# Attention B: value products cut into half-width pieces, row-maximum work for the first group moved into its main loop, and the value copy split into three parts

A Trainium2 kernel in raw Bass, reviewed for correctness before it was run.

## The reference

~~~python
import numpy as np
import jax
import jax.numpy as jnp
def _softmax(x, axis=-1):
    return jax.nn.softmax(x, axis=axis)
def _gelu(x):
    return jax.nn.gelu(x, approximate=True)
def _silu(x):
    return jax.nn.silu(x)
def _sigmoid(x):
    return jax.nn.sigmoid(x)
def _layernorm(x, axis=-1, eps=1e-05):
    m = jnp.mean(x, axis=axis, keepdims=True)
    v = jnp.var(x, axis=axis, keepdims=True)
    return (x - m) / jnp.sqrt(v + eps)
def _scatter_add(tgt, idx, src, axis=0):
    return tgt.at[idx].add(src)
def _segment_sum(src, seg, n):
    return jax.ops.segment_sum(src, seg, n)
kernel_name = 'mk_hybrid_d1_jaxref_r8_f2486a'
def setup_inputs(seed: int=0):
    np.random.seed(seed)
    _w = jnp.asarray
    def _L0_attn_a_setup():
        import jax, jax.numpy as jnp
        import numpy as np
        EPS = 1e-06
        def rms_norm(x, scale):
            x32 = x.astype(jnp.float32)
            mean2 = jnp.mean(jnp.square(x32), axis=-1, keepdims=True)
            return x32 * jax.lax.rsqrt(mean2 + EPS) * scale
        key = jax.random.key(seed)
        ks = jax.random.split(key, 7)
        B, S, E, H, D = (2, 256, 256, 16, 128)
        w_std = 1.0 / np.sqrt(E)
        x = jax.random.normal(ks[0], (B, S, E), jnp.float32)
        wq = jax.random.normal(ks[1], (E, H, D), jnp.float32) * w_std
        wk = jax.random.normal(ks[2], (E, H, D), jnp.float32) * w_std
        wv = jax.random.normal(ks[3], (E, H, D), jnp.float32) * w_std
        wo = jax.random.normal(ks[4], (H, D, E), jnp.float32) * (1.0 / np.sqrt(H * D))
        q_scale = jnp.ones((D,), jnp.float32)
        k_scale = jnp.ones((D,), jnp.float32)
        return {'x': x, 'wq': wq, 'wk': wk, 'wv': wv, 'wo': wo, 'q_scale': q_scale, 'k_scale': k_scale}
    _L0_attn_a_in = _L0_attn_a_setup()
    def _L0_attn_b_setup():
        import jax, jax.numpy as jnp
        import numpy as np
        N_HEAD = 16
        N_EMBED = 256
        N_BLOCK = 256
        THETA = 10000.0
        def _rope_cos_sin(n_head, head_dim):
            freqs = THETA ** (-(jnp.arange(0, head_dim, 2, dtype=jnp.float32) / head_dim))
            t = jnp.arange(n_head, dtype=jnp.float32)
            ang = jnp.outer(t, freqs)
            return (jnp.cos(ang)[None, :, None, :], jnp.sin(ang)[None, :, None, :])
        def _apply_rope(x, cos, sin):
            B, H, T, hd = x.shape
            xp = x.reshape(B, H, T, hd // 2, 2)
            a, b = (xp[..., 0], xp[..., 1])
            out = jnp.stack([a * cos - b * sin, a * sin + b * cos], axis=-1)
            return out.reshape(B, H, T, hd)
        key = jax.random.key(seed)
        ks = jax.random.split(key, 5)
        E = N_EMBED
        x = jax.random.normal(ks[0], (2, 256, E), dtype=jnp.float32)
        s = 1.0 / np.sqrt(E)
        w_attn = jax.random.normal(ks[1], (E, 3 * E), dtype=jnp.float32) * s
        b_attn = jnp.zeros((3 * E,), dtype=jnp.float32)
        w_proj = jax.random.normal(ks[2], (E, E), dtype=jnp.float32) * s
        b_proj = jnp.zeros((E,), dtype=jnp.float32)
        return {'x': x, 'w_attn': w_attn, 'b_attn': b_attn, 'w_proj': w_proj, 'b_proj': b_proj}
    _L0_attn_b_in = _L0_attn_b_setup()
    def _L0_ffn_setup():
        import jax, jax.numpy as jnp
        import numpy as np
        DIM = 256
        INTER = 176
        N_EXPERTS = 16
        TOP_K = 2
        N_SHARED = 2
        SHARED_INTER = N_SHARED * INTER
        def _swiglu(t, wa, wb, wo):
            h = jax.nn.silu(t @ wa.T) * (t @ wb.T)
            return h @ wo.T
        key = jax.random.key(seed)
        ks = jax.random.split(key, 9)
        s = 0.02
        return {'x': jax.random.normal(ks[0], (4, 256, DIM), dtype=jnp.float32), 'gate_w': jax.random.normal(ks[1], (N_EXPERTS, DIM), dtype=jnp.float32) * s, 'w1': jax.random.normal(ks[2], (N_EXPERTS, INTER, DIM), dtype=jnp.float32) * s, 'w2': jax.random.normal(ks[3], (N_EXPERTS, DIM, INTER), dtype=jnp.float32) * s, 'w3': jax.random.normal(ks[4], (N_EXPERTS, INTER, DIM), dtype=jnp.float32) * s, 'sw1': jax.random.normal(ks[5], (SHARED_INTER, DIM), dtype=jnp.float32) * s, 'sw2': jax.random.normal(ks[6], (DIM, SHARED_INTER), dtype=jnp.float32) * s, 'sw3': jax.random.normal(ks[7], (SHARED_INTER, DIM), dtype=jnp.float32) * s}
    _L0_ffn_in = _L0_ffn_setup()
    _d = {'L0_attn_a_x': _L0_attn_a_in['x'], 'L0_attn_a_wq': _L0_attn_a_in['wq'], 'L0_attn_a_wk': _L0_attn_a_in['wk'], 'L0_attn_a_wv': _L0_attn_a_in['wv'], 'L0_attn_a_wo': _L0_attn_a_in['wo'], 'L0_attn_a_q_scale': _L0_attn_a_in['q_scale'], 'L0_attn_a_k_scale': _L0_attn_a_in['k_scale'], 'L0_attn_b_w_attn': _L0_attn_b_in['w_attn'], 'L0_attn_b_b_attn': _L0_attn_b_in['b_attn'], 'L0_attn_b_w_proj': _L0_attn_b_in['w_proj'], 'L0_attn_b_b_proj': _L0_attn_b_in['b_proj'], 'L0_ffn_gate_w': _L0_ffn_in['gate_w'], 'L0_ffn_w1': _L0_ffn_in['w1'], 'L0_ffn_w2': _L0_ffn_in['w2'], 'L0_ffn_w3': _L0_ffn_in['w3'], 'L0_ffn_sw1': _L0_ffn_in['sw1'], 'L0_ffn_sw2': _L0_ffn_in['sw2'], 'L0_ffn_sw3': _L0_ffn_in['sw3']}
    _x0 = _d['L0_attn_a_x']
    _d['L0_attn_a_x'] = jax.random.normal(jax.random.fold_in(jax.random.key(seed), 1), (1, 1024, 256), dtype=_x0.dtype)
    del _x0
    return _d
def reference(L0_attn_a_x, L0_attn_a_wq, L0_attn_a_wk, L0_attn_a_wv, L0_attn_a_wo, L0_attn_a_q_scale, L0_attn_a_k_scale, L0_attn_b_w_attn, L0_attn_b_b_attn, L0_attn_b_w_proj, L0_attn_b_b_proj, L0_ffn_gate_w, L0_ffn_w1, L0_ffn_w2, L0_ffn_w3, L0_ffn_sw1, L0_ffn_sw2, L0_ffn_sw3):
    def _L0_attn_a_ref(x, wq, wk, wv, wo, q_scale, k_scale):
        import jax, jax.numpy as jnp
        import numpy as np
        EPS = 1e-06
        def rms_norm(x, scale):
            x32 = x.astype(jnp.float32)
            mean2 = jnp.mean(jnp.square(x32), axis=-1, keepdims=True)
            return x32 * jax.lax.rsqrt(mean2 + EPS) * scale
        q = jnp.einsum('bse,ehd->bshd', x, wq)
        k = jnp.einsum('bse,ehd->bshd', x, wk)
        v = jnp.einsum('bse,ehd->bshd', x, wv)
        qn = rms_norm(q, q_scale)
        kn = rms_norm(k, k_scale)
        scores = jnp.einsum('bqhd,bkhd->bhqk', qn, kn)
        attn = jax.nn.softmax(scores, axis=-1)
        out = jnp.einsum('bhqk,bkhd->bqhd', attn, v)
        return jnp.einsum('bqhd,hde->bqe', out, wo)
    def _L0_attn_b_ref(x, w_attn, b_attn, w_proj, b_proj):
        import jax, jax.numpy as jnp
        import numpy as np
        N_HEAD = 16
        N_EMBED = 256
        N_BLOCK = 256
        THETA = 10000.0
        def _rope_cos_sin(n_head, head_dim):
            freqs = THETA ** (-(jnp.arange(0, head_dim, 2, dtype=jnp.float32) / head_dim))
            t = jnp.arange(n_head, dtype=jnp.float32)
            ang = jnp.outer(t, freqs)
            return (jnp.cos(ang)[None, :, None, :], jnp.sin(ang)[None, :, None, :])
        def _apply_rope(x, cos, sin):
            B, H, T, hd = x.shape
            xp = x.reshape(B, H, T, hd // 2, 2)
            a, b = (xp[..., 0], xp[..., 1])
            out = jnp.stack([a * cos - b * sin, a * sin + b * cos], axis=-1)
            return out.reshape(B, H, T, hd)
        B, T, E = x.shape
        H = N_HEAD
        hd = E // H
        qkv = x @ w_attn + b_attn
        q, k, v = jnp.split(qkv, 3, axis=-1)
        q = q.reshape(B, T, H, hd).transpose(0, 2, 1, 3)
        k = k.reshape(B, T, H, hd).transpose(0, 2, 1, 3)
        v = v.reshape(B, T, H, hd).transpose(0, 2, 1, 3)
        cos, sin = _rope_cos_sin(H, hd)
        q = _apply_rope(q, cos, sin)
        k = _apply_rope(k, cos, sin)
        scores = jnp.einsum('bhtd,bhsd->bhts', q, k)
        causal = jnp.tril(jnp.ones((T, T), dtype=bool))
        scores = jnp.where(causal[None, None], scores, jnp.float32(-jnp.inf))
        attn = jax.nn.softmax(scores, axis=-1) * E ** (-0.5)
        o = jnp.einsum('bhts,bhsd->bhtd', attn, v)
        o = o.transpose(0, 2, 1, 3).reshape(B, T, E)
        return o @ w_proj + b_proj
    def _L0_ffn_ref(x, gate_w, w1, w2, w3, sw1, sw2, sw3):
        import jax, jax.numpy as jnp
        import numpy as np
        DIM = 256
        INTER = 176
        N_EXPERTS = 16
        TOP_K = 2
        N_SHARED = 2
        SHARED_INTER = N_SHARED * INTER
        def _swiglu(t, wa, wb, wo):
            h = jax.nn.silu(t @ wa.T) * (t @ wb.T)
            return h @ wo.T
        shape = x.shape
        t = x.reshape(-1, DIM)
        scores = jax.nn.softmax(t @ gate_w.T, axis=-1)
        weights, indices = jax.lax.top_k(scores, TOP_K)
        y = jnp.zeros_like(t)
        for e in range(N_EXPERTS):
            w_e = jnp.sum(jnp.where(indices == e, weights, 0.0), axis=-1)
            y = y + _swiglu(t, w1[e], w3[e], w2[e]) * w_e[:, None]
        z = _swiglu(t, sw1, sw3, sw2)
        return (y + z).reshape(shape)
    x = L0_attn_a_x
    x = x + _L0_attn_a_ref(_layernorm(x, axis=-1), L0_attn_a_wq, L0_attn_a_wk, L0_attn_a_wv, L0_attn_a_wo, L0_attn_a_q_scale, L0_attn_a_k_scale)
    x = x + _L0_ffn_ref(_layernorm(x, axis=-1), L0_ffn_gate_w, L0_ffn_w1, L0_ffn_w2, L0_ffn_w3, L0_ffn_sw1, L0_ffn_sw2, L0_ffn_sw3)
    x = x + _L0_attn_b_ref(_layernorm(x, axis=-1), L0_attn_b_w_attn, L0_attn_b_b_attn, L0_attn_b_w_proj, L0_attn_b_b_proj)
    x = x + _L0_ffn_ref(_layernorm(x, axis=-1), L0_ffn_gate_w, L0_ffn_w1, L0_ffn_w2, L0_ffn_w3, L0_ffn_sw1, L0_ffn_sw2, L0_ffn_sw3)
    return x
_drawn_inputs = setup_inputs
def setup_inputs(seed=0):
    import zlib
    import numpy as np
    out = dict(_drawn_inputs(seed))
    spreads = {'L0_attn_a_q_scale': (1.0, 0.2),
     'L0_attn_a_k_scale': (1.0, 0.2),
     'L0_attn_b_b_attn': (0.0, 0.8),
     'L0_attn_b_b_proj': (0.0, 0.1)}
    factors = {'L0_ffn_gate_w': 8.0,
     'L0_ffn_w1': 8.0,
     'L0_ffn_w2': 8.0,
     'L0_ffn_w3': 8.0,
     'L0_ffn_sw1': 3.005,
     'L0_ffn_sw2': 2.726,
     'L0_ffn_sw3': 4.414}
    for name, (base, spread) in spreads.items():
        noise = np.random.default_rng([zlib.crc32(name.encode()), seed]).standard_normal(out[name].shape)
        drawn = base * np.exp(spread * noise) if base else spread * noise
        out[name] = jnp.asarray(drawn.astype(out[name].dtype))
    for name, factor in factors.items():
        out[name] = (out[name] * factor).astype(out[name].dtype)
    return out
~~~

## The kernel before

This version passed the check below.

Parts that the change does not touch are left out, as marked.

~~~python
from contextlib import ExitStack
import numpy as np
import concourse.bass as bass
from concourse import mybir
F32 = mybir.dt.float32
F32R = mybir.dt.float32r
BF16 = mybir.dt.bfloat16
I32 = mybir.dt.int32
ALU = mybir.AluOpType
ACT = mybir.ActivationFunctionType
AX = mybir.AxisListType
ds = bass.ds
P = 128
N = 1024
E = 256
NT = N // P
NE = E // P
HA, DA = 16, 128
HB, DB = 16, 16
EXPERTS, INTER = 16, 176
BLOCKS = (2 * N + EXPERTS * (P - 1)) // P
F = 2 * INTER
F3 = F - 2 * P
LN_EPS = 1e-5
RMS_EPS = 1e-6
MASKED = -1e30
# ... lines 27 to 35 left out
def after(eng, sem, value):
    if isinstance(value, int) and value <= 0:
        return
    eng.wait_ge(sem, value)
def own_slot(eng, met):
    eng.sem_inc(met, 1)
def f32(ap):
# ... lines 43 to 125 left out
def attention_a(nc, scope, m, w_qkv, w_o, q_scale, k_scale):
# ... lines 127 to 189 left out
    PAIRS = HA // 2
# ... lines 191 to 198 left out
    with nc.Block() as block:
        @block.sync
        def _(sp):
# ... lines 202 to 209 left out
            with sp.Fori(1, PAIRS) as i:
                for c in range(2):
                    sp.wait_ge(w_split, i * 2 + (c - 1))
                    sp.dma_start(w_raw[c][:, :, :],
                                 w_qkv[ds(i * 2 + c, 1)].rearrange("a p e c -> (a p) e c")).then_inc(w_in[c], 16)
            sp.wait_ge(xs_cleared, 16)
        @block.gpsimd
        def _(pool):
            def split_w(h, c):
                pool.wait_ge(w_in[c], (h // 2 if isinstance(h, int) else h[0]) * 16 + 16)
                after(pool, qkv_mm, (h if isinstance(h, int) else h[1]) * 8)
                own_slot(pool, met)
# ... lines 222 to 283 left out
        def _(act):
# ... lines 285 to 310 left out
            def pt_out(g, t):
                J = t // 2
# ... lines 313 to 318 left out
            def o_out(J, j):
                act.wait_ge(pv_mm, J * 2 + 2)
                after(act, op_mm, J - 3)
                nc.scalar.activation(ot_hi[:, 2 * P * j:2 * P * (j + 1)], pv_ps[:, 0:2 * P], ACT.Copy)\
# ... lines 323 to 357 left out
        def _(dve):
# ... lines 359 to 371 left out
            def qk_out(p, c, b):
                for r in range(2):
                    dve.wait_ge(qk_hi_out, p * 4 + (2 * b + r + 1))
                    cols = slice(512 * b, 512 * (b + 1))
                    nc.vector.scalar_tensor_tensor(
                        out=qk_lo[c][:, r, cols], in0=t_ps[r][:, :, :].rearrange("p a b -> p (a b)"),
                        scalar=scales[:, r:r + 1], in1=f32(qk_hi[c][:, r, cols]),
                        op0=ALU.mult, op1=ALU.subtract).then_inc(qk_lo_out, 1)
            def max_of(g, q):
                dve.wait_ge(s_mm, g + 1)
                after(dve, s_exp, g - 1)
# ... lines 383 to 448 left out
        def _(pe):
# ... lines 450 to 491 left out
            def pv_half(J, j, a, c):
# ... lines 493 to 497 left out
                for k in range(4):
                    kb = 4 * a + k
                    last = three(nc, pv_ps[:, 0:2 * P], v_hi[c][:, kb, :], v_lo[c][:, kb, :],
                                 pt_hi[j % 2][:, kb, :], pt_lo[j % 2][:, kb, :], kb == 0, kb == NT - 1)
                last.then_inc(pv_mm, 1)
            pv_head = [0]
            def project(h, j):
# ... lines 505 to 556 left out
def mixture(nc, scope, tag, m, w13, w2a, w2b, shared, more=(), store=None):
# ... lines 558 to 578 left out
    G = [P, NT, EXPERTS]
# ... lines 580 to 621 left out
    EARLY = 5
# ... lines 623 to 633 left out
    with nc.Block() as block:
        @block.sync
        def _(sp):
            def load(b, c):
                src = m.xs[ds(b, 1)].rearrange("a p c -> (a p) c")
                sp.dma_start(xg[c][:, :], src).then_inc(xg_in[c], 16)
            def save(b, c):
                c %= 2
# ... lines 642 to 691 left out
        def _(act):
# ... lines 693 to 717 left out
            def y_of(b, c):
                c %= 2
                act.wait_ge(b_y, b + 1)
                if not (isinstance(b, int) and b < 2):
                    act.wait_ge(b_stored[c], stored_before(b, c))
                nc.scalar.activation(y_b[c][:, :], y_ps[c][:, 0:E], ACT.Copy).then_inc(b_y_out, 1)
            def stored_before(b, c):
                return 16 * (b // 2) if isinstance(b, int) else (b - c) * 8
            xt_out(0, 0)
            xt_out(1, 1)
# ... lines 728 to 739 left out
            y_of(b + 1, (b + 1) % 2)
            for t in range(EARLY, NT):
                shared_tile(t)
        @block.vector
        def _(dve):
            chain = Chain(dve, chain_sem)
            V = nc.vector
            dve.wait_ge(logits, 1)
            lg = x_ps[0][:, 0:NT * EXPERTS].rearrange("p (t e) -> p t e", e=EXPERTS)
            chain(V.tensor_reduce(key[:, :], lg, AX.X, ALU.max))
            V.tensor_tensor(shifted[:, :, :], lg, bc(key[:, :]), ALU.subtract).then_inc(less_max, 1)
            dve.wait_ge(exped, 1)
# ... lines 752 to 755 left out
            def choose(scores, i):
                chain(V.tensor_reduce(top[i][:, :], scores[:, :, :], AX.X, ALU.max))
                chain(V.tensor_tensor(hit[:, :, :], scores[:, :, :], bc(top[i][:, :]), ALU.is_equal))
                chain(V.tensor_tensor(hit[:, :, :], hit[:, :, :],
                                      rank[:, :].unsqueeze(1).broadcast_to(G), ALU.mult))
                chain(V.tensor_reduce(key[:, :], hit[:, :, :], AX.X, ALU.max))
                chain(V.tensor_tensor(pick[i][:, :, :], hit[:, :, :], bc(key[:, :]), ALU.is_equal))
            choose(prob, 0)
# ... lines 764 to 782 left out
            for i in range(2):
                chain(V.tensor_tensor(hit[:, :, :], prob[:, :, :], pick[i][:, :, :], ALU.mult))
                chain(V.tensor_reduce(slot[i][:, :], hit[:, :, :], AX.X, ALU.add))
                last = V.tensor_copy(slot_i[i][:, :], slot[i][:, :])
                if i == 0:
                    chain(last)
# ... lines 789 to 803 left out
            def shared_add(t):
                dve.wait_ge(y_mm, t + 1)
                V.tensor_tensor(m.x[:, t, :], m.x[:, t, :], y_ps[t % 2][:, 0:E], ALU.add).then_inc(y_out, 1)
            for t in range(EARLY):
                shared_tile(t)
                if t:
                    shared_add(t - 1)
            shared_add(EARLY - 1)
            if "vector" in more:
                more["vector"](dve)
# ... lines 814 to 833 left out
            ht_of(BLOCKS - 1, (BLOCKS - 1) % 2)
            for t in range(EARLY, NT):
                shared_tile(t)
                if t > EARLY:
                    shared_add(t - 1)
            shared_add(NT - 1)
# ... lines 840 to 849 left out
        def _(pe):
# ... lines 851 to 856 left out
            def count():
                pe.wait_ge(chosen_set, 1)
                out = x_ps[1]
                W = NT * EXPERTS
# ... lines 861 to 870 left out
            def shared_up(t):
                rows = slice(t * P, (t + 1) * P)
                if t == EARLY:
                    pe.wait_ge(b_hid, BLOCKS)
                for i, free, done in ((0, silu_out, a_mm), (1, h_out, b_mm)):
# ... lines 876 to 881 left out
            def shared_ht(t):
                pe.wait_ge(h_out, t + 1)
                after(pe, h_lo_out, t)
                if t == EARLY:
                    pe.wait_ge(b_ht_out, BLOCKS)
                for k in range(3):
# ... lines 888 to 890 left out
            def shared_down(t):
                pe.wait_ge(h_lo_out, t + 1)
                after(pe, y_out, t - 1)
                if t == EARLY:
                    pe.wait_ge(b_y_out, BLOCKS)
                q = t % 2
                for k in range(3):
                    r = P if k < 2 else F3
                    last = three(nc, y_ps[q][:, 0:E], ht_hi[q][0:r, k, :], ht_lo[q][0:r, k, :],
                                 shared.hi2[0:r, k, :], shared.lo2[0:r, k, :], k == 0, k == 2)
                last.then_inc(y_mm, 1)
            def shared_tiles(t0, t1, between):
# ... lines 903 to 909 left out
                shared_down(t1 - 1)
            shared_tiles(0, EARLY, count)
            def expert_of(b):
                return pe.value_load(owner_i[0:1, b:b + 1] if isinstance(b, int) else owner_i[0:1, ds(b, 1)],
                                     min_val=0, max_val=EXPERTS - 1)
            def x_t(b, c):
                pe.wait_ge(xg_in[c], 16 * (b // 4) + 16 if isinstance(b, int) else (b - c) * 4 + 16)
                after(pe, b_xt_out, b - 1)
                for e in range(NE):
                    last = nc.tensor.transpose(x_ps[c % 2][:, e * P:(e + 1) * P], xg[c][:, e * P:(e + 1) * P], m.ident[:, :])
                last.then_inc(b_xt, 1)
            def up(b, c):
# ... lines 922 to 925 left out
                for k in range(NE):
                    w = w13_sb[:, ds(e, 1), k, :].rearrange("p a c -> p (a c)")
                    last = nc.tensor.matmul(u_ps[c][:, 0:2 * INTER], xt[c][:, k, :], w, start=k == 0, stop=k == NE - 1)
                last.then_inc(b_up, 1)
# ... lines 930 to 936 left out
            def down(b, c):
# ... lines 938 to 941 left out
                for k in range(2):
                    w = w2_sb[:, ds(e, 1), k, :].rearrange("p a c -> p (a c)")
                    last = nc.tensor.matmul(y_ps[c][:, 0:E], ht_b[c][:, k, :], w, start=k == 0, stop=k == 1)
                last.then_inc(b_y, 1)
            pe.wait_ge(owners_set, 1)
            pe.wait_ge(w_in, 16 * 6)
            pe.wait_ge(h_lo_out, EARLY)
            pe.wait_ge(y_out, EARLY)
            x_t(0, 0)
            x_t(1, 1)
# ... lines 952 to 967 left out
            down(b + 1, (b + 1) % 2)
            shared_tiles(EARLY, NT, lambda: None)
def attention_b(nc, scope, m, w, w_proj, b_proj):
    mk = m.inner(scope, "b")
    S = 6 * DB
    VW = 32
    GH = 4
    v_ext = mk.sb("v_ext", [P, NT, HB, VW])
    qst = mk.sb("qst", [P, HB, N], BF16)
    kst = mk.sb("kst", [P, HB, N], BF16)
    o_sb = mk.sb("o_sb", [P, NT, E])
    QS = "hmlhmh"
    KS = "hhhmml"
    with ExitStack() as inner:
        pk = m.inner(inner, "bp")
        NB = 3
# ... lines 984 to 993 left out
        def qk_of(t):
            return qk_ps[t % 2][:, :].rearrange("p (r h d) -> p r h d", r=2, d=DB)
        with nc.Block() as block:
            @block.gpsimd
            def _(pool):
# ... lines 999 to 1001 left out
                for b in range(NB):
                    for i in range(GH):
                        sel = stack[b][:, 1, :, S // DB, :].rearrange("p (g h) (k j) -> p h j g k", h=GH, j=GH)
                        nc.gpsimd.memset(sel[:, i, i, :, 0:3], 1.0)
                nc.gpsimd.memset(v_ext[:, :, :, DB:DB + 1], 1.0)
                nc.gpsimd.memset(v_ext[:, :, :, DB + 1:VW], 0.0).then_inc(v_set, 1)
                for t in range(NT):
                    s = stack[t % NB]
# ... lines 1010 to 1016 left out
            def _(act):
# ... lines 1018 to 1022 left out
                for t in range(NT + 2):
# ... lines 1024 to 1029 left out
                    if t < NT:
                        act.wait_ge(resid, t + 1)
                        nc.scalar.activation(stack[t % NB][:, :, :, 4, :], res[t % 2][:, :, :, :], ACT.Copy)\
                            .then_inc(mid, 1)
                        nc.scalar.activation(v_ext[:, t, :, 0:DB],
                                             v_ps[t % 2][:, 0:E].rearrange("p (h d) -> p h d", d=DB), ACT.Copy)\
                            .then_inc(v_out, 1)
# ... lines 1037 to 1065 left out
            def _(pe):
                def project(t):
                    after(pe, resid, t - 1)
                    after(pe, v_out, t - 1)
                    rows = slice(t * P, (t + 1) * P)
                    for bank, cols in ((qk_ps[t % 2][:, :], slice(0, 2 * E)),
                                       (v_ps[t % 2][:, 0:E], slice(2 * E, 3 * E))):
                        for e in range(NE):
                            three(nc, bank, m.xnt_hi[:, e, rows], m.xnt_lo[:, e, rows],
# ... lines 1075 to 1078 left out
                def transpose_stacks(t):
                    pe.wait_ge(stacked, t + 1)
                    pe.wait_ge(high_copied, t + 1)
                    for k in range(4):
                        after(pe, q_stored if k < 2 else k_stored, t * 2 - 1 + k % 2)
                        for i in range(8):
                            last = nc.tensor.transpose(
# ... lines 1086 to 1089 left out
                for t in range(NT + 2):
                    if t < NT:
                        project(t)
                    if t >= 2:
                        transpose_stacks(t - 2)
    with ExitStack() as inner:
        ak = m.inner(inner, "ba")
        HALF = NT // 2
        C = N // 2
        vg = ak.sb("vg", [P, NT, GH * VW])
        pt = [[ak.sb(f"pt{j}{i}", [P, N]) for i in range(GH)] for j in range(2)]
        neg = [ak.sb(f"neg{k}", [P, NT, GH]) for k in range(2)]
        rest = ak.sb("rest", [P, HALF, GH])
        parts = [ak.sb(f"parts{k}", [P, HALF, VW], BF16) for k in range(2)]
        parts_t = ak.sb("parts_t", [P, C], BF16)
        ot = [ak.sb(f"ot{i}", [P, C]) for i in range(2)]
        rsum = ak.sb("rsum", [P, HALF, GH])
        max_ps = [ak.ps(f"max_ps{i}", [P, 512]) for i in range(2)]
        st_ps = [ak.ps(f"st_ps{i}", [P, N]) for i in range(2)]
        pv_ps = ak.ps("pv_ps", [P, 512])
        mix_ps = ak.ps("mix_ps", [P, 512])
        met, parts_zero, vg_ready = ak.sem("met"), ak.sem("parts_zero"), ak.sem("vg_ready")
        max_mm = ak.sem("max_mm")
        max_out = ak.sem("max_out")
        parts_set = ak.sem("parts_set")
        parts_mm = ak.sem("parts_mm")
        parts_out = ak.sem("parts_out")
        folded = ak.sem("folded")
        st_mm = ak.sem("st_mm")
        st_exp = ak.sem("st_exp")
        pv_mm = ak.sem("pv_mm")
        ot_out = ak.sem("ot_out")
        ob_t = ak.sem("ob_t")
        o_out = ak.sem("o_out")
        rs, chain_sem = ak.sem("rs"), ak.sem("chain")
        GROUPS = HB // GH
        def units_of(t, c0, c1):
            per = min(GH, C // (c1 - c0))
            return [(t, range(i, i + per), c0, c1) for i in range(0, GH, per)]
        max_units = [u for t in range(HALF) for u in units_of(t, 0, (t + 1) * P)]
        MA = len(max_units)
        for t in range(HALF, NT):
            max_units += units_of(t, 0, C) + units_of(t, C, (t + 1) * P)
        MU = len(max_units)
        assert MU % 2 == 0
        def tile_of(c, kb, offset):
            return (kb, min(C, (c + 1) * C - kb * P), offset)
        slots2 = []
        for c in range(2):
            for kb in range(0, (c + 1) * HALF, 2):
                first = tile_of(c, kb, 0)
                slots2.append((c, [first, tile_of(c, kb + 1, first[1])]))
        SL = len(slots2)
        FIRST = [j for j in range(SL) if j == 0 or slots2[j][0] != slots2[j - 1][0]]
        LAST = [FIRST[1] - 1, SL - 1]
        PU = SL * GH
        assert SL % 2 == 0
        def max_steps(u):
            return range(MU * u // PU, MU * (u + 1) // PU)
        def of_heads(tensor, g, i, rows, c0, c1):
            return tensor[rows, g * GH + i, c0:c1] if isinstance(g, int) else \
                tensor[rows, ds(g * GH + i, 1), c0:c1].rearrange("p a c -> p (a c)")
        def over_groups(eng, group):
            group(0)
            with eng.Fori(1, GROUPS - 1) as g:
                group(g)
            group(GROUPS - 1)
        def last_group(g):
            return isinstance(g, int) and g == GROUPS - 1
        with nc.Block() as block:
            @block.gpsimd
            def _(pool):
                for k in range(2):
                    last = nc.gpsimd.memset(parts[k][:, :, :], 0.0)
                last.then_inc(parts_zero, 1)
                def group(g):
                    after(pool, pv_mm, g * 2 * SL)
                    src = v_ext[:, :, g * GH:(g + 1) * GH, :] if isinstance(g, int) else v_ext[:, :, ds(g * GH, GH), :]
                    own_slot(pool, met)
                    nc.gpsimd.tensor_copy(vg[:, :, :].rearrange("p t (h d) -> p t h d", d=VW), src)\
                        .then_inc(vg_ready, 1)
                over_groups(pool, group)
            @block.scalar
            def _(act):
                def copy_parts(n):
                    act.wait_ge(parts_mm, n + 1)
                    after(act, folded, n)
                    nc.scalar.activation(parts_t[S:P, :], mix_ps[S:P, :], ACT.Copy).then_inc(parts_out, 1)
                def exp_of(g, u):
                    j, i = u // GH, u % GH
                    act.wait_ge(st_mm, g * PU + u + 1)
                    after(act, pv_mm, (g * SL + j - 1) * 2)
                    w = sum(w for _, w, _ in slots2[j][1])
                    nc.scalar.activation(pt[j % 2][i][:, 0:w], st_ps[u % 2][:, 0:w], ACT.Exp).then_inc(st_exp, 1)
                def out_t(g, c):
                    act.wait_ge(pv_mm, (g * SL + LAST[c] + 1) * 2)
                    after(act, ob_t, g * 2 + (c - 1))
                    nc.scalar.activation(ot[c][:, :], pv_ps[:, :], ACT.Copy).then_inc(ot_out, 1)
                def group(g):
                    for u in range(PU):
                        exp_of(g, u)
                        if u == 2:
                            copy_parts(g * 2 + 1)
                        if u == 3 and not (isinstance(g, int) and g == 0):
                            out_t(g - 1, 1)
                        if u == 10 and not last_group(g):
                            copy_parts(g * 2 + 2)
                        if u == 13:
                            out_t(g, 0)
                copy_parts(0)
                over_groups(act, group)
                out_t(GROUPS - 1, 1)
            @block.vector
            def _(dve):
                chain = Chain(dve, chain_sem)
                def max_of(g, k):
                    t, heads, c0, c1 = max_units[k]
                    w = c1 - c0
                    dve.wait_ge(max_mm, g * MU + k + 1)
                    nc.vector.tensor_reduce(
                        neg[c0 // C][:, t, heads[0]:heads[-1] + 1],
                        max_ps[k % 2][:, 0:len(heads) * w].rearrange("p (h c) -> p h c", c=w),
                        AX.X, ALU.max, negate=True).then_inc(max_out, 1)
                    if k == MA - 1:
                        split_max(g, 0)
                    if k == MU - 1:
                        split_max(g, 1)
                def split_max(g, c):
                    tiles = slice(c * HALF, (c + 1) * HALF)
                    dve.wait_ge(max_out, g * MU + (MU if c else MA))
                    after(dve, parts_mm, g * 2 + (c - 1))
                    chain.begin(g * 7 + 3 * c)
                    if c:
                        chain(nc.vector.tensor_tensor(neg[0][:, tiles, :], neg[0][:, tiles, :],
                                                      neg[1][:, tiles, :], ALU.min))
                    high, mid, low = (parts[c][:, :, k * GH:(k + 1) * GH] for k in range(3))
                    chain(nc.vector.tensor_copy(high, neg[0][:, tiles, :]))
                    chain(nc.vector.tensor_tensor(rest[:, :, :], neg[0][:, tiles, :], high, ALU.subtract))
                    chain(nc.vector.tensor_copy(mid, rest[:, :, :]))
                    nc.vector.tensor_tensor(low, rest[:, :, :], mid, ALU.subtract).then_inc(parts_set, 1)
                def fold(g, c):
                    dve.wait_ge(parts_out, g * 2 + c + 1)
                    cols = slice(c * C, (c + 1) * C)
                    dst = qst[S:P, g * GH:(g + 1) * GH, cols] if isinstance(g, int) else \
                        qst[S:P, ds(g * GH, GH), cols]
                    nc.vector.tensor_copy(dst, parts_t[S:P, :].unsqueeze(1).broadcast_to([P - S, GH, C]))\
                        .then_inc(folded, 1)
                def finish(g, c):
                    dve.wait_ge(ob_t, g * 2 + c + 1)
                    got = mix_ps[:, :].rearrange("p (t h d) -> p t h d", h=GH, d=VW)
                    after(dve, o_out, g * 2 + c)
                    nc.vector.reciprocal(rsum[:, :, :], got[:, :, :, DB]).then_inc(rs, 1)
                    dve.wait_ge(rs, g * 2 + c + 1)
                    tiles = slice(c * HALF, (c + 1) * HALF)
                    dst = o_sb[:, tiles, g * GH * DB:(g + 1) * GH * DB] if isinstance(g, int) else \
                        o_sb[:, tiles, ds(g * (GH * DB), GH * DB)]
                    nc.vector.scalar_tensor_tensor(
                        out=dst.rearrange("p t (h d) -> p t h d", d=DB), in0=got[:, :, :, 0:DB],
                        scalar=float(E) ** -0.5, in1=rsum[:, :, :].unsqueeze(3).broadcast_to([P, HALF, GH, DB]),
                        op0=ALU.mult, op1=ALU.mult).then_inc(o_out, 1)
                def group(g):
                    for u in range(PU):
                        if not last_group(g):
                            for k in max_steps(u):
                                max_of(g + 1, k)
                        if u == 4:
                            fold(g, 1)
                        if u == 7 and not (isinstance(g, int) and g == 0):
                            finish(g - 1, 1)
                        if u == 12 and not last_group(g):
                            fold(g + 1, 0)
                        if u == 17:
                            finish(g, 0)
                dve.wait_ge(parts_zero, 1)
                for k in range(MU):
                    max_of(0, k)
                    if k == MA + 8:
                        fold(0, 0)
                over_groups(dve, group)
                finish(GROUPS - 1, 1)
            @block.tensor
            def _(pe):
                def max_scores(g, k):
                    t, heads, c0, c1 = max_units[k]
                    w = c1 - c0
                    after(pe, max_out, g * MU + k - 1)
                    for n, i in enumerate(heads):
                        out = max_ps[k % 2][:, n * w:(n + 1) * w]
                        masked = c1 > t * P
                        last = nc.tensor.matmul(out, of_heads(qst, g, i, slice(0, S), t * P, (t + 1) * P),
                                                of_heads(kst, g, i, slice(0, S), c0, c1),
                                                start=True, stop=not masked)
                        if masked:
                            last = nc.tensor.matmul(out[:, w - P:w], m.ident_bf[:, :], m.mask[:, :],
                                                    start=False, stop=True)
                    last.then_inc(max_mm, 1)
                def mix_free(uses_parts, uses_out):
                    after(pe, parts_out, uses_parts)
                    after(pe, o_out, uses_out)
                def parts_tr(g, c, outs):
                    pe.wait_ge(parts_set, g * 2 + c + 1)
                    mix_free(g * 2 + c, outs)
                    for t in range(HALF):
                        last = nc.tensor.matmul(mix_ps[S:P, t * P:(t + 1) * P], parts[c][:, t, :], m.ident_bf[:, :],
                                                start=True, stop=True)
                    last.then_inc(parts_mm, 1)
                def scores_t(g, u):
                    j, i = u // GH, u % GH
                    c, tiles = slots2[j]
                    after(pe, st_exp, g * PU + u - 1)
                    if i == 0 and j in FIRST:
                        pe.wait_ge(folded, g * 2 + c + 1)
                    for kb, w, offset in tiles:
                        out = st_ps[u % 2][:, offset:offset + w]
                        masked = kb >= c * HALF
                        last = nc.tensor.matmul(out, of_heads(kst, g, i, slice(0, P), kb * P, (kb + 1) * P),
                                                of_heads(qst, g, i, slice(0, P), (c + 1) * C - w, (c + 1) * C),
                                                start=True, stop=not masked)
                        if masked:
                            last = nc.tensor.matmul(out[:, 0:P], m.ident_bf[:, :], m.mask_t[:, :],
                                                    start=False, stop=True)
                    last.then_inc(st_mm, 1)
                def times_v(g, j, a):
                    c, tiles = slots2[j]
                    kb, w, offset = tiles[a]
                    pe.wait_ge(st_exp, g * PU + (j + 1) * GH)
                    if j in FIRST and a == 0:
                        after(pe, ot_out, g * 2 + c)
                    if j == 0 and a == 0:
                        pe.wait_ge(vg_ready, g + 1)
                    for i in range(GH):
                        last = nc.tensor.matmul(pv_ps[VW * i:VW * (i + 1), C - w:C], vg[:, kb, VW * i:VW * (i + 1)],
                                                pt[j % 2][i][:, offset:offset + w], start=kb == 0,
                                                stop=j in LAST and a == 1, skip_group_check=True)
                    last.then_inc(pv_mm, 1)
                def back(g, c, outs):
                    pe.wait_ge(ot_out, g * 2 + c + 1)
                    mix_free(outs, g * 2 + c)
                    for t in range(HALF):
                        last = nc.tensor.transpose(mix_ps[:, t * P:(t + 1) * P], ot[c][:, t * P:(t + 1) * P],
                                                   m.ident[:, :])
                    last.then_inc(ob_t, 1)
                def group(g):
                    first = isinstance(g, int) and g == 0
                    for u in range(PU):
                        scores_t(g, u)
                        if not last_group(g):
                            for k in max_steps(u):
                                max_scores(g + 1, k)
                        if u < 2 and not first:
                            times_v(g - 1, SL - 1, u)
                        if u > GH and u % 2:
                            times_v(g, u // GH - 1, u % GH // 2)
                        if u == 1:
                            parts_tr(g, 1, g * 2 - 1)
                        if u == 5 and not first:
                            back(g - 1, 1, g * 2 + 2)
                        if u == 9 and not last_group(g):
                            parts_tr(g + 1, 0, g * 2)
                        if u == 15:
                            back(g, 0, g * 2 + (2 if last_group(g) else 3))
                for k in range(MU):
                    max_scores(0, k)
                    if k == MA + 4:
                        parts_tr(0, 0, 0)
                over_groups(pe, group)
                for a in range(2):
                    times_v(GROUPS - 1, SL - 1, a)
                back(GROUPS - 1, 1, 2 * GROUPS)
    with ExitStack() as inner:
        ok = m.inner(inner, "bo")
        w_raw, w_hi, w_lo = ok.sb("w_raw", [P, NE, E]), ok.sb("w_hi", [P, NE, E], F32R), ok.sb("w_lo", [P, NE, E], F32R)
        bias = ok.sb("bias", [P, E])
        w_in, hi_set, w_split = ok.sem("w_in"), ok.sem("hi_set"), ok.sem("w_split")
        ot_hi, ot_lo = ok.sb("ot_hi", [P, NE, N], F32R), ok.sb("ot_lo", [P, NE, N], F32R)
        o_ps = [ok.ps(f"o_ps{i}", [P, NE, 2 * P]) for i in range(4)]
        y_ps = [ok.ps(f"y_ps{i}", [P, 512]) for i in range(2)]
        biased, o_t, hi_out, lo_out, y_mm, y_out = (ok.sem("biased"), ok.sem("o_t"), ok.sem("hi_out"), ok.sem("lo_out"),
                                                    ok.sem("y_mm"), ok.sem("y_out"))
        with nc.Block() as block:
            @block.sync
            def _(sp):
                sp.dma_start(w_raw[:, :, :], w_proj).then_inc(w_in, 16)
                sp.dma_start(bias[:, :], b_proj.broadcast_to([P, E])).then_inc(w_in, 16)
            @block.scalar
            def _(act):
                act.wait_ge(w_in, 32)
                nc.scalar.activation(w_hi[:, :, :], w_raw[:, :, :], ACT.Copy).then_inc(hi_set, 1)
                for u in range(4):
# ... lines 1379 to 1382 left out
            def _(dve):
# ... lines 1384 to 1389 left out
                for u in range(4):
                    dve.wait_ge(hi_out, u + 1)
                    cols = slice(2 * P * u, 2 * P * (u + 1))
                    nc.vector.tensor_tensor(ot_lo[:, :, cols], o_ps[u][:, :, :], f32(ot_hi[:, :, cols]),
                                            ALU.subtract).then_inc(lo_out, 1)
# ... lines 1395 to 1399 left out
            def _(pe):
# ... lines 1401 to 1407 left out
                for t in range(NT):
                    pe.wait_ge(lo_out, t // 2 + 1)
                    after(pe, y_out, t - 1)
                    rows = slice(t * P, (t + 1) * P)
                    for e in range(NE):
                        last = three(nc, y_ps[t % 2][:, 0:E], ot_hi[:, e, rows], ot_lo[:, e, rows],
                                     w_hi[:, e, :], w_lo[:, e, :], e == 0, e == NE - 1)
                    last.then_inc(y_mm, 1)
class SharedExpert:
# ... lines 1417 to 1420 left out
    def steps(self, nc, m, gate, s13, s2a, s2b):
# ... lines 1422 to 1426 left out
        def load(sp):
            for (raw, _, _), src in zip(parts, (s13, s2a, s2b)):
                sp.dma_start(raw, src).then_inc(loaded, 16)
            sp.dma_start(self.gate[:, :, :], gate).then_inc(loaded, 16)
        def high(act):
# ... lines 1432 to 1434 left out
        def low(dve):
            dve.wait_ge(hi_set, 3)
            for raw, hi, lo in parts:
                nc.vector.tensor_tensor(lo, raw, f32(hi), ALU.subtract).then_inc(lo_set, 1)
        return {"sync": load, "scalar": high, "vector": low}
class AttentionWeights:
    def __init__(self, m):
# ... lines 1442 to 1444 left out
    def steps(self, nc, m, ones, w_attn, b_attn, rope):
# ... lines 1446 to 1456 left out
        def rotate(pool):
            pool.wait_ge(loaded, 16 * 3)
            done = 0
            for rows, n, w in ((P, NE, raw[:, :, 0:2 * E]), (1, 1, raw_bias[:, 0:2 * E].unsqueeze(1))):
                w = w.rearrange("p n (r c) -> p n r c", r=2)
                sines = by_sin[0:rows, 0:n, :, :]
                def table(k):
                    return turn[0:rows, k, :].unsqueeze(1).unsqueeze(1).broadcast_to([rows, n, 2, E])
                for e in range(n):
                    for k in range(2):
# ... lines 1467 to 1484 left out
        def low(dve):
            dve.wait_ge(hi_set, len(pairs))
            for whole, hi, lo in pairs:
                nc.vector.tensor_tensor(lo, whole, f32(hi), ALU.subtract).then_inc(lo_set, 1)
        return {"sync": load, "pool": rotate, "scalar": high, "vector": low}
class Memory:
    def __init__(self, nc, scope, tag):
        self.nc, self.scope, self.tag = nc, scope, tag
    def inner(self, scope, tag):
        return Memory(self.nc, scope, tag)
    def sb(self, name, shape, dt=F32):
        return self.scope.enter_context(self.nc.sbuf_tensor(f"{self.tag}_{name}", shape, dt))
    def ps(self, name, shape, dt=F32):
        return self.scope.enter_context(self.nc.psum_tensor(f"{self.tag}_{name}", shape, dt))
    def sem(self, name):
        return self.nc.alloc_semaphore(f"{self.tag}_{name}")
def program(nc, x, w_qkv, w_o, q_scale, k_scale, w_attn, b_attn, rope, w_proj, b_proj, gate, w13, w2a, w2b,
            s13, s2a, s2b, out):
    with ExitStack() as ctx:
# ... lines 1504 to 1514 left out
        m.xs = nc.dram_tensor("sorted_rows", (BLOCKS, P, E), F32, kind="Internal").ap()
        m.ys = nc.dram_tensor("sorted_results", (BLOCKS, P, E), F32, kind="Internal").ap()
# ... lines 1517 to 1552 left out
def rope_table():
# ... lines 1554 to 1556 left out
    sin = np.stack([-np.sin(angle), np.sin(angle)], axis=-1)
    return np.stack([cos.reshape(-1), sin.reshape(-1)]).astype(np.float32)[None]
def kernel(**inputs):
    import concourse.bacc as bacc
    from concourse.bass_utils import run_bass_kernel_spmd
    def part(name):
        return np.asarray(inputs[name])
    def tiles(a):
        return np.ascontiguousarray(a.reshape(-1, P, *a.shape[1:]).swapaxes(0, 1))
    qkv = np.concatenate([part(f"L0_attn_a_w{c}") for c in "qkv"], axis=2)
    qkv = qkv.reshape(NE, P, HA, 3 * DA).transpose(2, 1, 0, 3)
# ... lines 1568 to 1572 left out
    arrays = {
        "x": tiles(part("L0_attn_a_x")[0]),
        "w_qkv": np.ascontiguousarray(qkv),
        "w_o": np.ascontiguousarray(part("L0_attn_a_wo").transpose(1, 0, 2)),
        "q_scale": part("L0_attn_a_q_scale")[:, None],
        "k_scale": part("L0_attn_a_k_scale")[:, None],
        "w_attn": tiles(part("L0_attn_b_w_attn")),
        "b_attn": part("L0_attn_b_b_attn")[None],
        "rope": rope_table(),
        "w_proj": tiles(part("L0_attn_b_w_proj")),
        "b_proj": part("L0_attn_b_b_proj")[None],
        "gate": tiles(part("L0_ffn_gate_w").T),
        "w13": np.ascontiguousarray(w13),
        "w2a": np.ascontiguousarray(w2[0:P]),
        "w2b": np.ascontiguousarray(w2[P:INTER]),
        "s13": tiles(s13.T),
        "s2a": tiles(s2[0:2 * P]),
        "s2b": np.ascontiguousarray(s2[2 * P:F]),
    }
    nc = bacc.Bacc("TRN2", target_bir_lowering=False, num_devices=1)
    aps = [nc.dram_tensor(f"in_{name}", a.shape, F32, kind="ExternalInput").ap() for name, a in arrays.items()]
    out = nc.dram_tensor("out", (P, NT, E), F32, kind="ExternalOutput").ap()
    program(nc, *aps, out)
    r = run_bass_kernel_spmd(nc, [{f"in_{name}": a for name, a in arrays.items()}], core_ids=[0])
    return r.results[0]["out"].transpose(1, 0, 2).reshape(1, N, E)
~~~

## The change

The change evens out the TensorE stream of the second attention. Each probability-times-value step becomes four half-width pieces per slot, one issued beside each score unit with a lag of five units. The second half of group 0's row maxima moves out of the prologue and is computed beside group 0's first score units. The GpSimd copy of the values is split into three tile ranges, so that the next group's early tiles can be refilled while the current group still uses the late ones.

~~~diff
--- before.py
+++ after.py
@@ -1107,8 +1107,9 @@
         max_ps = [ak.ps(f"max_ps{i}", [P, 512]) for i in range(2)]
         st_ps = [ak.ps(f"st_ps{i}", [P, N]) for i in range(2)]
         pv_ps = ak.ps("pv_ps", [P, 512])
         mix_ps = ak.ps("mix_ps", [P, 512])
+        V_PARTS = [(slice(0, 4), 3), (slice(4, 6), 4), (slice(6, 8), 5)]
         met, parts_zero, vg_ready = ak.sem("met"), ak.sem("parts_zero"), ak.sem("vg_ready")
         max_mm = ak.sem("max_mm")
         max_out = ak.sem("max_out")
         parts_set = ak.sem("parts_set")
@@ -1143,10 +1144,24 @@
         FIRST = [j for j in range(SL) if j == 0 or slots2[j][0] != slots2[j - 1][0]]
         LAST = [FIRST[1] - 1, SL - 1]
         PU = SL * GH
         assert SL % 2 == 0
-        def max_steps(u):
-            return range(MU * u // PU, MU * (u + 1) // PU)
+        PIECES = 4
+        LAG = GH + 1
+        EARLY = FIRST[1] * GH
+        def max_steps(g, u):
+            if isinstance(g, int) and g == 0:
+                n, k = EARLY - 2, MU - MA
+                if u < n:
+                    return [(0, MA + i) for i in range(k * u // n, k * (u + 1) // n)]
+                n = PU - EARLY
+                u = max(u, EARLY) - EARLY if u >= EARLY else -1
+                return [(1, i) for i in range(MU * u // n, MU * (u + 1) // n)] if u >= 0 else []
+            if last_group(g):
+                return []
+            return [(g + 1, i) for i in range(MU * u // PU, MU * (u + 1) // PU)]
+        def at(g, first, others):
+            return first if isinstance(g, int) and g == 0 else others
         def of_heads(tensor, g, i, rows, c0, c1):
             return tensor[rows, g * GH + i, c0:c1] if isinstance(g, int) else \
                 tensor[rows, ds(g * GH + i, 1), c0:c1].rearrange("p a c -> p (a c)")
         def over_groups(eng, group):
@@ -1162,13 +1177,15 @@
                 for k in range(2):
                     last = nc.gpsimd.memset(parts[k][:, :, :], 0.0)
                 last.then_inc(parts_zero, 1)
                 def group(g):
-                    after(pool, pv_mm, g * 2 * SL)
-                    src = v_ext[:, :, g * GH:(g + 1) * GH, :] if isinstance(g, int) else v_ext[:, :, ds(g * GH, GH), :]
-                    own_slot(pool, met)
-                    nc.gpsimd.tensor_copy(vg[:, :, :].rearrange("p t (h d) -> p t h d", d=VW), src)\
-                        .then_inc(vg_ready, 1)
+                    for tiles, slot in V_PARTS:
+                        after(pool, pv_mm, (g * SL + (slot + 1 - SL)) * PIECES)
+                        src = v_ext[:, tiles, g * GH:(g + 1) * GH, :] if isinstance(g, int) else \
+                            v_ext[:, tiles, ds(g * GH, GH), :]
+                        own_slot(pool, met)
+                        nc.gpsimd.tensor_copy(vg[:, tiles, :].rearrange("p t (h d) -> p t h d", d=VW), src)\
+                            .then_inc(vg_ready, 1)
                 over_groups(pool, group)
             @block.scalar
             def _(act):
                 def copy_parts(n):
@@ -1177,25 +1194,25 @@
                     nc.scalar.activation(parts_t[S:P, :], mix_ps[S:P, :], ACT.Copy).then_inc(parts_out, 1)
                 def exp_of(g, u):
                     j, i = u // GH, u % GH
                     act.wait_ge(st_mm, g * PU + u + 1)
-                    after(act, pv_mm, (g * SL + j - 1) * 2)
+                    after(act, pv_mm, (g * SL + (j - 1)) * PIECES)
                     w = sum(w for _, w, _ in slots2[j][1])
                     nc.scalar.activation(pt[j % 2][i][:, 0:w], st_ps[u % 2][:, 0:w], ACT.Exp).then_inc(st_exp, 1)
                 def out_t(g, c):
-                    act.wait_ge(pv_mm, (g * SL + LAST[c] + 1) * 2)
+                    act.wait_ge(pv_mm, (g * SL + (LAST[c] + 1)) * PIECES)
                     after(act, ob_t, g * 2 + (c - 1))
                     nc.scalar.activation(ot[c][:, :], pv_ps[:, :], ACT.Copy).then_inc(ot_out, 1)
                 def group(g):
                     for u in range(PU):
                         exp_of(g, u)
-                        if u == 2:
+                        if u == at(g, 7, 2):
                             copy_parts(g * 2 + 1)
-                        if u == 3 and not (isinstance(g, int) and g == 0):
+                        if u == LAG - 1 and not (isinstance(g, int) and g == 0):
                             out_t(g - 1, 1)
-                        if u == 10 and not last_group(g):
+                        if u == at(g, 15, 10) and not last_group(g):
                             copy_parts(g * 2 + 2)
-                        if u == 13:
+                        if u == FIRST[1] * GH + LAG - 1:
                             out_t(g, 0)
                 copy_parts(0)
                 over_groups(act, group)
                 out_t(GROUPS - 1, 1)
@@ -1248,24 +1265,22 @@
                         scalar=float(E) ** -0.5, in1=rsum[:, :, :].unsqueeze(3).broadcast_to([P, HALF, GH, DB]),
                         op0=ALU.mult, op1=ALU.mult).then_inc(o_out, 1)
                 def group(g):
                     for u in range(PU):
-                        if not last_group(g):
-                            for k in max_steps(u):
-                                max_of(g + 1, k)
-                        if u == 4:
+                        for of, k in max_steps(g, u):
+                            max_of(of, k)
+                        if u == at(g, 7, 4):
                             fold(g, 1)
-                        if u == 7 and not (isinstance(g, int) and g == 0):
+                        if u == 8 and not (isinstance(g, int) and g == 0):
                             finish(g - 1, 1)
-                        if u == 12 and not last_group(g):
+                        if u == at(g, 16, 12) and not last_group(g):
                             fold(g + 1, 0)
-                        if u == 17:
+                        if u == 18:
                             finish(g, 0)
                 dve.wait_ge(parts_zero, 1)
-                for k in range(MU):
+                for k in range(MA):
                     max_of(0, k)
-                    if k == MA + 8:
-                        fold(0, 0)
+                fold(0, 0)
                 over_groups(dve, group)
                 finish(GROUPS - 1, 1)
             @block.tensor
             def _(pe):
@@ -1308,19 +1323,21 @@
                         if masked:
                             last = nc.tensor.matmul(out[:, 0:P], m.ident_bf[:, :], m.mask_t[:, :],
                                                     start=False, stop=True)
                     last.then_inc(st_mm, 1)
-                def times_v(g, j, a):
+                def times_v(g, n):
+                    j, a, half = n // PIECES, n % PIECES // 2, n % 2
                     c, tiles = slots2[j]
                     kb, w, offset = tiles[a]
+                    x, y = w // 2 * half, w // 2 * (half + 1)
                     pe.wait_ge(st_exp, g * PU + (j + 1) * GH)
-                    if j in FIRST and a == 0:
+                    if j in FIRST and n % PIECES == 0:
                         after(pe, ot_out, g * 2 + c)
-                    if j == 0 and a == 0:
-                        pe.wait_ge(vg_ready, g + 1)
+                    pe.wait_ge(vg_ready, g * 3 + (1 + (kb >= 4) + (kb >= 6)))
                     for i in range(GH):
-                        last = nc.tensor.matmul(pv_ps[VW * i:VW * (i + 1), C - w:C], vg[:, kb, VW * i:VW * (i + 1)],
-                                                pt[j % 2][i][:, offset:offset + w], start=kb == 0,
+                        last = nc.tensor.matmul(pv_ps[VW * i:VW * (i + 1), C - w + x:C - w + y],
+                                                vg[:, kb, VW * i:VW * (i + 1)],
+                                                pt[j % 2][i][:, offset + x:offset + y], start=kb == 0,
                                                 stop=j in LAST and a == 1, skip_group_check=True)
                     last.then_inc(pv_mm, 1)
                 def back(g, c, outs):
                     pe.wait_ge(ot_out, g * 2 + c + 1)
@@ -1332,30 +1349,31 @@
                 def group(g):
                     first = isinstance(g, int) and g == 0
                     for u in range(PU):
                         scores_t(g, u)
-                        if not last_group(g):
-                            for k in max_steps(u):
-                                max_scores(g + 1, k)
-                        if u < 2 and not first:
-                            times_v(g - 1, SL - 1, u)
-                        if u > GH and u % 2:
-                            times_v(g, u // GH - 1, u % GH // 2)
-                        if u == 1:
+                        beside = max_steps(g, u)
+                        for of, k in beside[0:len(beside) // 2]:
+                            max_scores(of, k)
+                        if u < LAG and not first:
+                            times_v(g - 1, PU - LAG + u)
+                        if u >= LAG:
+                            times_v(g, u - LAG)
+                        for of, k in beside[len(beside) // 2:]:
+                            max_scores(of, k)
+                        if u == at(g, 7, 1):
                             parts_tr(g, 1, g * 2 - 1)
-                        if u == 5 and not first:
+                        if u == 6 and not first:
                             back(g - 1, 1, g * 2 + 2)
-                        if u == 9 and not last_group(g):
+                        if u == at(g, 14, 9) and not last_group(g):
                             parts_tr(g + 1, 0, g * 2)
-                        if u == 15:
+                        if u == 16:
                             back(g, 0, g * 2 + (2 if last_group(g) else 3))
-                for k in range(MU):
+                for k in range(MA):
                     max_scores(0, k)
-                    if k == MA + 4:
-                        parts_tr(0, 0, 0)
+                parts_tr(0, 0, 0)
                 over_groups(pe, group)
-                for a in range(2):
-                    times_v(GROUPS - 1, SL - 1, a)
+                for n in range(PU - LAG, PU):
+                    times_v(GROUPS - 1, n)
                 back(GROUPS - 1, 1, 2 * GROUPS)
     with ExitStack() as inner:
         ok = m.inner(inner, "bo")
         w_raw, w_hi, w_lo = ok.sb("w_raw", [P, NE, E]), ok.sb("w_hi", [P, NE, E], F32R), ok.sb("w_lo", [P, NE, E], F32R)
~~~

## The check

The check is the build for the chip, then a run in the instruction-level simulator with its race detector on. The run must end, and the outputs must be finite and agree with the reference within bounds. The ways it can end:

A. it passes
B. a data race: two accesses to the same memory (SBUF, PSUM or DRAM) that nothing orders, a PSUM bank conflict among them
C. a semaphore race: a wait that different increments can meet, or an increment or clear that is not ordered with a wait and can change what the wait sees
D. deadlock or hang: instructions wait on each other for ever, whether the build finds the cycle, the simulator stops, or the run times out
E. NaN or inf turns up in an output or on the way
F. wrong values: finite, but they differ from the reference by more than the check allows
G. a read of memory that was never written or still holds another tile's data, or an access out of bounds
H. the build refuses the kernel: no space, an operand or instruction that the hardware rules do not allow, or a check of the builder such as low-precision accumulation
I. the chip stops the program with an error

## The review, before the run

Constants: `SL`=6, `PU`=24, `MA`=11, `MU`=38, `FIRST`=[0,2], `LAST`=[1,5], `LAG`=5, local `EARLY`=8.

**Semaphore counts.** `times_v` increments `pv_mm` 24 times per group, in order of n.
- `exp_of` waits for `(g * SL + (j - 1)) * PIECES`, so slot j-2, the previous user of `pt[j % 2]`, is finished. Safe.
- `out_t` waits for 8 or 24 pieces within the group. The next chunk's first piece waits on `ot_out` through `n % PIECES == 0`. Safe.

**`vg`.** Tiles 0:4, 4:6 and 6:8 are last read by slots 3, 4 and 5. The GpSimd waits for group 1 are 16, 20 and 24, which match. The PE waits for `g * 3 + 1`, `+2` or `+3` according to kb. Safe.

**Row maxima.** In group 0, units 0..5 issue k=11..37, and units 8..23 issue all 38 of group 1. The order stays monotone, so `max_mm`, `max_out` and the parity of `max_ps` hold. `split_max` still runs in the order (0,0), (0,1), (1,0), which `chain.begin(g * 7 + 3 * c)` needs.

**Deadlock.**
- Group 0: `split_max(0,1)` falls at DVE unit 5, `parts_tr(0,1)` at PE unit 7, `copy_parts(1)` after ACT unit 7, and `fold(0,1)` at DVE unit 7. `scores_t(0,8)` then finds `folded` >= 2.
- `split_max(1,0)` falls at unit 12, `parts_tr(1,0)` at 14, the copy at 15, and `fold(1,0)` and `back(0,0)` at 16.
- Later groups: `times_v(g-1,23)` comes at PE unit 4, `out_t(g-1,1)` at ACT unit 4, and `times_v(g,0)` at PE unit 5. No cycle.

**`mix_ps`.** The order of its users is unchanged, and their `parts_out` and `o_out` thresholds still match. `fold` writes rows 96:128. `max_scores` reads rows 0:96, and chunk 0 scores read only columns below 512. No race found.

**PSUM accumulation in `pv_ps`.** This place deserves the least trust. Each head owns one 32-partition quadrant of a single 2 KiB bank. Previously one matmul with `start=kb == 0` covered all 512 columns of that quadrant. Now kb=0 is issued as two matmuls, columns 0:256 and then 256:512, and both carry `start=kb == 0`.

The Trainium skill, "PSUM — Partial Sum Buffer", states that a starting matmul clears the written bits of the whole bank in the quadrants it writes, whichever columns it touches. The data stay. So n=1 (kb=0, half 1) clears the bits that n=0 set on columns 0:256. The next non-starting matmul there overwrites the partial sum instead of adding.

- Chunk 0: kb=1 has w=384, so its half 0 covers columns 128:320. Columns 128:256 are overwritten, while 256:320 add correctly. Queries 128..255 lose keys 0..127.
- Chunk 1: kb=1 has w=512, so its half 0 overwrites columns 0:256. Queries 512..767 lose keys 0..127.

This happens for every head and group. `skip_group_check=True` turns off the group check that might have objected. These are all TensorE matmuls of one row tile, which complete in order, so no race is reported.

The denominator comes from the ones column through the same matmuls. It loses the same keys, so the result is a renormalised softmax over the remaining keys. The values stay finite, because the diagonal block always contributes. An underflow to a zero sum would need a score gap near 90, while score spread here is roughly 7.

**Size of the error.** 384 of 1024 rows are affected. The attention output is scaled by 1/16, so the direct error is perhaps a few hundredths. The final mixture then renormalises and routes on these rows, and some top-2 choices can flip and produce large errors. The hi/lo splits throughout suggest that the bounds expect near-fp32 agreement. The remaining doubts are a loose bound, or a simulator that clears only the written columns.

**Shapes.** The half widths are 256, 192, 128 and 64, all inside the bank. `offset + x:offset + y` stays inside `pt`. Fine.

Chances: A 0.11, B 0.02, C 0.01, D 0.02, E 0.02, F 0.78, G 0.01, H 0.02, I 0.01.

Forecast: F

## The result

The version gave wrong values.

~~~text
output 0 (1, 1024, 256): relative error 2.246e-02 (under 2e-2 is asked for); farthest at (0, 179, 168): 0.6642918586730957 for -9.539823532104492
~~~

## The repair

A later version passed the same check. Against the failing version:

~~~diff
--- before.py
+++ after.py
@@ -1330,19 +1330,20 @@
                     kb, w, offset = tiles[a]
                     x, y = w // 2 * half, w // 2 * (half + 1)
                     pe.wait_ge(st_exp, g * PU + (j + 1) * GH)
                     if j in FIRST and n % PIECES == 0:
                         after(pe, ot_out, g * 2 + c)
                     pe.wait_ge(vg_ready, g * 3 + (1 + (kb >= 4) + (kb >= 6)))
                     for i in range(GH):
                         last = nc.tensor.matmul(pv_ps[VW * i:VW * (i + 1), C - w + x:C - w + y],
                                                 vg[:, kb, VW * i:VW * (i + 1)],
-                                                pt[j % 2][i][:, offset + x:offset + y], start=kb == 0,
+                                                pt[j % 2][i][:, offset + x:offset + y],
+                                                start=kb == 0 and half == 0,
                                                 stop=j in LAST and a == 1, skip_group_check=True)
                     last.then_inc(pv_mm, 1)
                 def back(g, c, outs):
                     pe.wait_ge(ot_out, g * 2 + c + 1)
                     mix_free(outs, g * 2 + c)
                     for t in range(HALF):
                         last = nc.tensor.transpose(mix_ps[:, t * P:(t + 1) * P], ot[c][:, t * P:(t + 1) * P],
                                                    m.ident[:, :])
                     last.then_inc(ob_t, 1)
~~~

## Why

The fault is the start flag in the new `times_v`. The old code did each key block with one matmul per head, over columns `C - w:C` of that head's quadrant, so `start=kb == 0` marked exactly one opening matmul per head and chunk. The change splits that matmul into two column halves and keeps `start=kb == 0` on both. Key block 0 now opens the same bank and quadrant twice.

For a head i the order in chunk 0 is as follows. The tiles are kb=0 with w=512, then kb=1 with w=384, then 256 and 128.

1. n=0 (kb=0, half 0) starts. It writes columns 0:256 and sets their written bits.
2. n=1 (kb=0, half 1) starts again, on columns 256:512. By the Trainium skill's page "PSUM — Partial Sum Buffer", a starting matmul clears the bits of the whole 2 KiB bank in the quadrants it writes. The bits of 0:256 go; the data remain.
3. n=2 (kb=1, half 0) does not start. `C - w` is 128 and half of w is 192, so it covers 128:320. On 128:256 the bits are clear, so it overwrites key block 0's contribution. On 256:320 the bits are set, so it adds.

Columns 0:128 are not touched again in chunk 0, and under the causal mask those queries need only key block 0, so they stay right. Queries 128..255 lose keys 0..127. In chunk 1 the first slot is j=2 (n=8 to 11) and kb=1 has w=512, so its half 0 overwrites columns 0:256. Queries 512..767 lose keys 0..127.

The softmax denominator is the ones column at `DB` of the same accumulation, so it loses the same keys. `finish` therefore divides a truncated sum by its matching truncated weight. The result is finite but wrong.

The tool's worst element is at row 179, inside 128..255. That query should see 180 keys and keeps 52. The message reports a relative error of 2.246e-02 against 2e-2.

The repair changes one expression to `start=kb == 0 and half == 0`. Half 0 clears the whole bank in that quadrant. Half 1 then finds clear bits on 256:512 and overwrites without clearing anything, and every later piece adds. This is a cure: each chunk has one starting matmul per quadrant again. Moving the argument `pt[j % 2][i][:, offset + x:offset + y]` to its own line has no effect. The repair leaves alone the row-maximum schedule, the `vg` split, and all waits and counts, and the version with them passed, so none of those fails the check by itself.

The evidence does not settle how the largest deviation arose. Read as a value against its reference, 0.664 for -9.540 is a gap of about 10, which is large for an attention output scaled by 1/16. A changed expert choice in the mixture that follows could explain it, but no per-row output or routing is shown.

## On a chip

Yes: the page "PSUM — Partial Sum Buffer" of the Trainium skill reports as measured on trn2 that a second starting matmul in a bank and quadrant clears the first group's bits, and that the next non-starting matmul then overwrites the partial sum with no error raised. The chip would lose the same keys silently. No chip run is shown.

## The review in hindsight

The forecast was right. The step that decided it was: "Now kb=0 is issued as two matmuls, columns 0:256 and then 256:512, and both carry `start=kb == 0`." The review then set this against the reach of a starting matmul, which is the bank and not the written columns, and worked out the lost rows. Its range of 128..255 contains the row the tool named.

One inference was wrong. "The hi/lo splits throughout suggest that the bounds expect near-fp32 agreement" took the kernel's arithmetic as evidence of the check's tolerance. The bound was 2e-2, and the version missed it only narrowly, at 2.246e-02. The doubt it listed beside this, "a loose bound", was nearer the truth than the 0.11 given to a pass suggests. The certain part was that the values are wrong; whether the check would notice was closer than the review made it.

## What to carry to other kernels

When a change splits one accumulating matmul into several column pieces of the same PSUM bank, recheck the start flag: on trn2 it clears the written bits of the whole bank in the quadrants written. While a partial sum there still has matmuls to come, a start on another piece loses it. In this kernel, with disjoint column halves, the start belongs on the first piece issued; the other half then finds clear bits and overwrites. List the pieces in issue order with their columns, and mark for each later piece whether its bits are set. On the chip, and in the simulator when the matmuls carry `skip_group_check=True` as here, a clear bit over a partial sum that is still needed loses that sum with no error, and if the denominator is accumulated in the same place the result can stay finite and miss a tolerance by only a little.
